# A change to a kernel

A Trainium2 kernel in Tile. Each change is traced through the code before it is run; then its result is given, and at the end why.

## The reference

~~~python
import numpy as np
import jax
import jax.numpy as jnp
def _softmax(x, axis=-1):
    return jax.nn.softmax(x, axis=axis)
def _gelu(x):
    return jax.nn.gelu(x, approximate=True)
def _silu(x):
    return jax.nn.silu(x)
def _sigmoid(x):
    return jax.nn.sigmoid(x)
def _layernorm(x, axis=-1, eps=1e-5):
    m = jnp.mean(x, axis=axis, keepdims=True)
    v = jnp.var(x, axis=axis, keepdims=True)
    return (x - m) / jnp.sqrt(v + eps)
def _scatter_add(tgt, idx, src, axis=0):
    return tgt.at[idx].add(src)
def _segment_sum(src, seg, n):
    return jax.ops.segment_sum(src, seg, n)
kernel_name = 'mk_adj_resnorm_d4_adj_128_c5e0f7'
def setup_inputs(seed: int = 0):
    np.random.seed(seed)
    _w = jnp.asarray
    def _rec_inputs():
        import jax
        import jax.numpy as jnp
        _gk = jax.random.key(seed)
        x = -0.003407 + 1.001 * jax.random.normal(jax.random.fold_in(_gk, 1), (3327, 128), jnp.float32)
        _w = (1.0 + jnp.arange(3327, dtype=jnp.float32)) ** -0.5
        _w = _w / _w.mean()
        _pij = jnp.clip(0.00120228 * _w[:, None] * _w[None, :], 0.0, 1.0)
        _a = jax.random.uniform(jax.random.fold_in(_gk, 2), (3327, 3327)) < _pij
        _a = jnp.logical_or(_a, jnp.swapaxes(_a, -1, -2))
        _a = jnp.logical_or(_a, jnp.eye(3327, dtype=bool))
        _af = _a.astype(jnp.float32)
        _af = _af * jax.random.uniform(jax.random.fold_in(_gk, 3), (3327, 3327), jnp.float32, 0.05, 5.06092)
        adj = _af
        return x, adj
    x, adj = _rec_inputs()
    def _L0_gnn_setup():
        import jax, jax.numpy as jnp
        import numpy as np
        N = 1024
        D = 128
        H = 8
        key = jax.random.key(seed)
        ks = jax.random.split(key, 7)
        s = (D * H) ** (-0.5)
        return {'x': jax.random.normal(ks[0], (N, D), dtype=jnp.float32), 'spatial_encoding': jax.random.normal(ks[1], (N, N), dtype=jnp.float32), 'edge_encoding': jax.random.normal(ks[2], (N, N), dtype=jnp.float32), 'Wq': jax.random.normal(ks[3], (D * H, D), dtype=jnp.float32) * s, 'Wk': jax.random.normal(ks[4], (D * H, D), dtype=jnp.float32) * s, 'Wv': jax.random.normal(ks[5], (D * H, D), dtype=jnp.float32) * s, 'Wo': jax.random.normal(ks[6], (D, D * H), dtype=jnp.float32) * s}
    _L0_gnn_all = _L0_gnn_setup()
    _L0_gnn_in = {k: v for k, v in _L0_gnn_all.items() if k in ('Wq', 'Wk', 'Wv', 'Wo', )}
    del _L0_gnn_all
    def _L1_gnn_setup():
        import jax, jax.numpy as jnp
        import numpy as np
        N = 8192
        F_IN = 128
        F_OUT = 128
        key = jax.random.key(seed)
        k1, k2, k3, k4 = jax.random.split(key, 4)
        x = jax.random.normal(k1, (N, F_IN), dtype=jnp.float32)
        adjacency = jax.random.uniform(k2, (N, N), dtype=jnp.float32)
        W = jax.random.normal(k3, (F_OUT, F_IN), dtype=jnp.float32) * (1.0 / np.sqrt(F_IN))
        b = jax.random.normal(k4, (F_OUT,), dtype=jnp.float32) * 0.01
        return {'x': x, 'adjacency': adjacency, 'W': W, 'b': b}
    _L1_gnn_all = _L1_gnn_setup()
    _L1_gnn_in = {k: v for k, v in _L1_gnn_all.items() if k in ('W', 'b', )}
    del _L1_gnn_all
    def _L2_gnn_setup():
        import jax, jax.numpy as jnp
        import numpy as np
        N = 16384
        IN_DIM = 128
        OUT_DIM = 128
        def _message(X, A, W):
            deg = jnp.sum(A, axis=1, keepdims=True)
            A_norm = A / jnp.where(deg > 0, deg, 1.0)
            return A_norm @ X @ W
        key = jax.random.key(seed)
        k1, k2, k3, k4 = jax.random.split(key, 4)
        X = jax.random.normal(k1, (N, IN_DIM), dtype=jnp.float32)
        A = jax.random.uniform(k2, (N, N), dtype=jnp.float32)
        W_in = jax.random.normal(k3, (IN_DIM, OUT_DIM), dtype=jnp.float32) / np.sqrt(IN_DIM)
        W_out = jax.random.normal(k4, (IN_DIM, OUT_DIM), dtype=jnp.float32) / np.sqrt(IN_DIM)
        return {'X': X, 'A': A, 'W_in': W_in, 'W_out': W_out}
    _L2_gnn_all = _L2_gnn_setup()
    _L2_gnn_in = {k: v for k, v in _L2_gnn_all.items() if k in ('W_in', 'W_out', )}
    del _L2_gnn_all
    def _L3_gnn_setup():
        import jax, jax.numpy as jnp
        import numpy as np
        N = 16384
        F_IN = 128
        F_OUT = 128
        key = jax.random.key(seed)
        k1, k2, k3, k4 = jax.random.split(key, 4)
        x = jax.random.normal(k1, (N, F_IN), dtype=jnp.float32)
        adj = jax.random.uniform(k2, (N, N), dtype=jnp.float32)
        bound = 1.0 / np.sqrt(2 * F_IN)
        W = jax.random.uniform(k3, (F_OUT, 2 * F_IN), minval=-bound, maxval=bound, dtype=jnp.float32)
        b = jax.random.uniform(k4, (F_OUT,), minval=-bound, maxval=bound, dtype=jnp.float32)
        return {'x': x, 'adj': adj, 'W': W, 'b': b}
    _L3_gnn_all = _L3_gnn_setup()
    _L3_gnn_in = {k: v for k, v in _L3_gnn_all.items() if k in ('W', 'b', )}
    del _L3_gnn_all
    return {
        "x": x,
        "adj": adj,
        "L0_gnn_Wq": _L0_gnn_in["Wq"],
        "L0_gnn_Wk": _L0_gnn_in["Wk"],
        "L0_gnn_Wv": _L0_gnn_in["Wv"],
        "L0_gnn_Wo": _L0_gnn_in["Wo"],
        "L1_gnn_W": _L1_gnn_in["W"],
        "L1_gnn_b": _L1_gnn_in["b"],
        "L2_gnn_W_in": _L2_gnn_in["W_in"],
        "L2_gnn_W_out": _L2_gnn_in["W_out"],
        "L3_gnn_W": _L3_gnn_in["W"],
        "L3_gnn_b": _L3_gnn_in["b"],
    }
def reference(x, adj, L0_gnn_Wq, L0_gnn_Wk, L0_gnn_Wv, L0_gnn_Wo, L1_gnn_W, L1_gnn_b, L2_gnn_W_in, L2_gnn_W_out, L3_gnn_W, L3_gnn_b):
    import jax
    import jax.numpy as jnp
    def _L0_gnn_ref(x, spatial_encoding, edge_encoding, Wq, Wk, Wv, Wo):
        import jax, jax.numpy as jnp
        import numpy as np
        N = 1024
        D = 128
        H = 8
        n, d = x.shape
        h = Wq.shape[0] // d
        scale = d ** (-0.5)
        q = (x @ Wq.T).reshape(d, n, h)
        k = (x @ Wk.T).reshape(d, n, h)
        v = (x @ Wv.T).reshape(d, n, h)
        a = jnp.einsum('dnh,dmh->dnm', q, k) * scale
        a = a + spatial_encoding + edge_encoding
        a = jax.nn.softmax(a, axis=2)
        out = jnp.einsum('dnm,dmh->dnh', a, v)
        out = out.reshape(n, h * d)
        return out @ Wo.T
    def _L1_gnn_ref(x, adjacency, W, b):
        import jax, jax.numpy as jnp
        import numpy as np
        N = 8192
        F_IN = 128
        F_OUT = 128
        a_hat = adjacency + jnp.eye(adjacency.shape[0], dtype=adjacency.dtype)
        dinv = jnp.sum(a_hat, axis=1) ** (-0.5)
        a_norm = dinv[:, None] * a_hat * dinv[None, :]
        support = x @ W.T + b
        return a_norm @ support
    def _L2_gnn_ref(X, A, W_in, W_out):
        import jax, jax.numpy as jnp
        import numpy as np
        N = 16384
        IN_DIM = 128
        OUT_DIM = 128
        def _message(X, A, W):
            deg = jnp.sum(A, axis=1, keepdims=True)
            A_norm = A / jnp.where(deg > 0, deg, 1.0)
            return A_norm @ X @ W
        X_in = _message(X, A, W_in)
        X_out = _message(X, A.T, W_out)
        return X_in + X_out
    def _L3_gnn_ref(x, adj, W, b):
        import jax, jax.numpy as jnp
        import numpy as np
        N = 16384
        F_IN = 128
        F_OUT = 128
        neigh = adj @ x
        W_self = W[:, :F_IN]
        W_neigh = W[:, F_IN:]
        return x @ W_self.T + neigh @ W_neigh.T + b
    x = _layernorm(x + _L0_gnn_ref(x, adj, adj, L0_gnn_Wq, L0_gnn_Wk, L0_gnn_Wv, L0_gnn_Wo), axis=-1)
    x = _layernorm(x + _L1_gnn_ref(x, adj, L1_gnn_W, L1_gnn_b), axis=-1)
    x = _layernorm(x + _L2_gnn_ref(x, adj, L2_gnn_W_in, L2_gnn_W_out), axis=-1)
    x = _layernorm(x + _L3_gnn_ref(x, adj, L3_gnn_W, L3_gnn_b), axis=-1)
    return x
~~~

## The kernel

This version passes the check below. Parts that the changes do not touch are left out, as marked.

~~~python
import math
from contextlib import ExitStack
import concourse.bass as bass
import concourse.tile as tile
from concourse import mybir
from concourse.bass import ds
from concourse.masks import make_identity
from concourse._compat import with_exitstack
F32 = mybir.dt.float32
F32R = mybir.dt.float32r
I32 = mybir.dt.int32
AF = mybir.ActivationFunctionType
ALU = mybir.AluOpType
AX = mybir.AxisListType
PSUM = bass.MemoryType.PSUM
DRAM = bass.MemoryType.DRAM
P = 128
GROUP = 4
PACK = 3
SUPER = 512
PIECE = 256
# ... lines 22 to 30 left out
BT = 9
# ... lines 32 to 34 left out
def kernel_body(ctx: ExitStack, tc: tile.TileContext, x, adj, wq, wk, wv, wo,
                            w1, b1, w2_in, w2_out, w3, b3, out):
    nc = tc.nc
    N, D = x.shape
    HD = wq.shape[0]
    H = HD // D
    T = (N + P - 1) // P
    NP = T * P
    assert D == P and NP == N + 1 and D % (GROUP * UNROLL) == 0 and H == 8
    SCALE = D ** -0.5
    A1 = H + 1
    SLOTS = D * N
    RS = SLOTS + 512
    NU = (N + SUPER - 1) // SUPER
    NPC = NP // PIECE
    NHG = D // GROUP
    KBS = [(0, 7), (7, 7), (14, 6), (20, 6)]
    assert KBS[-1][0] + KBS[-1][1] == T
    def tokens(t):
        return P - 1 if t == T - 1 else P
    def load_rows(eng, sb, dram, t):
        for a, n in spans(tokens(t)):
            eng.dma_start(out=sb[a:a + n, :], in_=dram[t * P + a:t * P + a + n, :])
    def store_rows(eng, dram, sb, t):
        for a, n in spans(tokens(t)):
            eng.dma_start(out=dram[t * P + a:t * P + a + n, :], in_=sb[a:a + n, :])
    def flat_ap(dram, at, pattern):
        f = dram.rearrange("r c -> (r c)")
        if isinstance(at, int):
            base = f[at:at + 1]
        else:
            base = f[ds(at, 1)]
        return bass.AP(base.tensor, base.offset, pattern)
    const = ctx.enter_context(tc.tile_pool(name="const", bufs=1))
    scratch = ctx.enter_context(tc.tile_pool(name="scratch", bufs=1, space=DRAM))
    ident = const.tile([P, P], F32, name="ident")
    make_identity(nc, ident)
    ones_row = const.tile([1, P], F32, name="ones_row")
    nc.gpsimd.memset(ones_row, 1.0)
    eps = const.tile([P, 1], F32, name="eps")
# ... lines 75 to 81 stand in the diff
    lead_s = [scratch.tile([2, SUPER], F32, name=f"lead_s{u}") for u in range(NU)]
    klead_s = scratch.tile([4 * H, 4 * P], F32, name="klead_s")
    w1T_s = scratch.tile([P, D], F32, name="w1T_s")
    w3T_s = scratch.tile([P, 2 * D], F32, name="w3T_s")
    woT_s = scratch.tile([P, HD], F32, name="woT_s")
    rowsum = const.tile([P, T], F32, name="rowsum")
    colsum = const.tile([P, T], F32, name="colsum")
    flag = const.tile([P, 1], I32, name="flag")
    rsum = const.tile([P, NU, 4], F32, name="rsum")
    csum = const.tile([P, NP // 32], F32, name="csum")
    def copy(i, dst, src):
        if i % 2:
            nc.scalar.copy(dst, src)
        else:
            nc.vector.tensor_copy(dst, src)
    def load_transposed(pool, psum, w, name):
# ... lines 98 to 101 left out
        for i in range(c // P):
            for a in range(r // P):
                ps = psum.tile([P, P], F32, tag="w_ps", name="w_ps")
                nc.tensor.transpose(ps, raw[:, a, i * P:(i + 1) * P], ident)
                copy(a, wT[:, i, a * P:(a + 1) * P], ps)
        return wT
    def load_by_h(pool, psum, w, name):
        raw = pool.tile([P, H, D], F32, tag="w_raw", name=f"{name}_raw")
        nc.sync.dma_start(out=raw, in_=w.rearrange("(j h) c -> j h c", h=H))
        wT = pool.tile([P, HD], F32, name=name)
        for h in range(H):
            ps = psum.tile([P, P], F32, tag="w_ps", name="w_ps")
            nc.tensor.transpose(ps, raw[:, h, :], ident)
            copy(h, wT[:, h * P:(h + 1) * P], ps)
        return wT
    def piece_load(pool, u, c):
        ai = pool.tile([P, 4, PIECE], F32, name="ai")
        w = min(PIECE, N - c * PIECE)
        rows = min(SUPER, N - u * SUPER)
        if rows < SUPER:
            nc.gpsimd.memset(ai, 0.0)
        elif w < PIECE:
            nc.gpsimd.memset(ai[:, :, w:PIECE], 0.0)
        for i in range(4):
            left = max(0, min(P, rows - i * P))
            at = (u * SUPER + i * P) * N + c * PIECE
            full = left // 32
            if full:
                nc.sync.dma_start(out=ai[32 * i:32 * i + 32, 0:full, 0:w],
                                  in_=flat_ap(adj, at, [[N, 32], [32 * N, full], [1, w]]))
            rest = left - 32 * full
            if rest:
                nc.sync.dma_start(out=ai[32 * i:32 * i + rest, full, 0:w],
                                  in_=flat_ap(adj, at + 32 * full * N, [[N, rest], [1, w]]))
        return ai
    maxima, sums = {}, {}
    def piece_work(pool, u, c, ai):
        nj = PIECE // 32
        w = min(PIECE, N - c * PIECE)
        at = pool.tile([P, nj, 4, 32], F32, name="at")
        nc.vector.transpose(at.rearrange("p j t b -> p t j b"), ai.rearrange("p t (j a) -> p t j a", a=32))
        yield at
        if c == 0:
            maxima[u] = pool.tile([P, 4, NPC], F32, name="pmax")
            sums[u] = pool.tile([P, 4, NPC], F32, name="psum")
        nc.vector.tensor_reduce(maxima[u][:, :, c], ai[:, :, 0:w], AX.X, ALU.max)
        yield at
# ... lines 149 to 161 stand in the diff
            t = 4 * u + i
            if t < T:
                for q in range(4):
                    nc.gpsimd.dma_start(
                        out=flat_ap(adjT_s, (t * P + 32 * q) * NP + c * PIECE, [[NP, 32], [P, ns], [1, P]]),
# ... lines 167 to 184 stand in the diff
            base = u * SUPER
            n = min(SUPER, N - base)
# ... lines 187 to 193 stand in the diff
            if rest:
                nc.gpsimd.memset(xr[96:P], 0.0)
            for a, n in ([(0, P)] if full == P else [(0, 112), (112, full - 112)]):
                nc.sync.dma_start(out=xr[a:a + n, 0:R, :],
                                  in_=flat_ap(x, (base + R * a) * D, [[R * D, n], [1, R * D]]))
# ... lines 199 to 208 stand in the diff
            for a, n, k in ([(0, P, R)] if full == P else [(0, 112, R), (112, full - 112, R), (full, 1, rest)]):
                eng.dma_start(out=flat_ap(dram, row * width + (base + R * a) * D, [[R * D, n], [width, H], [1, k * D]]),
                              in_=sb[a:a + n, :, 0:k, :].rearrange("p h r j -> p h (r j)"))
        def products(u, r, w):
            pp = pps.tile([P, HD], F32, tag="pp", name="pp")
# ... lines 214 to 274 stand in the diff
        nc.gpsimd.dma_start(out=w3T_s, in_=w3T.rearrange("p a b -> p (a b)"))
        wo_raw = pw.tile([P, HD], F32, tag="w_raw", name="wo_raw")
        nc.sync.dma_start(out=wo_raw, in_=wo)
        woT = pw.tile([P, HD], F32, name="woT")
        for h in range(H):
            ps = ppw.tile([P, P], F32, tag="w_ps", name="w_ps")
            nc.tensor.transpose(ps, wo_raw.rearrange("p (j h) -> p h j", h=H)[:, h, :], ident)
# ... lines 282 to 289 stand in the diff
        nc.vector.tensor_tensor(bound, topall[:, 0:1], topall[:, 1:2], ALU.mult)
        nc.vector.tensor_scalar(bound, bound, QK_SAFE / H / 1.001, None, ALU.is_gt)
        nc.vector.tensor_copy(flag, bound)
        zero = pw.tile([4 * H, 512], F32, name="zero")
        nc.vector.memset(zero, 0.0)
        one = pw.tile([1, 512], F32, name="one")
        nc.vector.memset(one, 1.0)
        nc.sync.dma_start(out=klead_s, in_=zero)
        for row in (0, 2 * H):
            nc.sync.dma_start(out=klead_s[row:row + 1, :], in_=one)
        nc.sync.dma_start(out=k_s[:, SLOTS:RS], in_=zero[0:2 * H, :])
    def attention():
        with tc.tile_pool(name="acc", bufs=1) as accp, tc.tile_pool(name="kq", bufs=3) as kq, \
                tc.tile_pool(name="ed", bufs=1) as ed, tc.tile_pool(name="ex", bufs=1) as ex, \
                tc.tile_pool(name="pe2", bufs=1) as pe, \
                tc.tile_pool(name="psc", bufs=1, space=PSUM) as psc:
# ... lines 306 to 309 left out
            for vp in v_pads:
                nc.gpsimd.memset(vp, 0.0)
                nc.gpsimd.memset(vp[:, 32:].rearrange("p (x c) -> p x c", c=32)[:, :, H:A1], 1.0)
            sc = [psc.tile([P, n, 512], F32, name=f"sc{i}") for i, n in enumerate((3, 2, 2))]
            o = psc.tile([P, 512], F32, name="o")
            subs = [(j, min(P, CW - j)) for j in range(0, CW, P)]
            blocks = [(min(c, N - CW), kb) for c in range(0, N, CW) for kb in range(len(KBS))]
            groups = [(b, g) for b in range(len(blocks)) for g in range(NHG)]
            steps = [(b, d) for b in range(len(blocks)) for d in range(D)]
            def load_edges(b):
                c0, kb = blocks[b]
                k0, nt = KBS[kb]
                w = min(nt * P, N - k0 * P)
                e = ed.tile([P, len(subs), 7 * P], F32, name="e_in")
                if w < nt * P:
                    nc.gpsimd.memset(e[:, :, w:nt * P], 0.0)
                nf = CW // P
                nc.sync.dma_start(out=e[:, 0:nf, 0:w],
                                  in_=flat_ap(adj, c0 * N + k0 * P, [[N, P], [P * N, nf], [1, w]]))
                nc.sync.dma_start(out=e[0:CW - nf * P, nf, 0:w],
                                  in_=flat_ap(adj, c0 * N + (nf * P * N + k0 * P), [[N, CW - nf * P], [1, w]]))
# ... lines 331 to 334 left out
            def load_heads(b, g):
                c0, kb = blocks[b]
                k0, nt = KBS[kb]
                ns = [(nt + 1) // 2, nt // 2]
# ... lines 339 to 343 left out
                for row, a, n in ((0, 0, 16), (16, H, H), (24, 0, H)):
                    nc.sync.dma_start(out=qf[row:row + n],
                                      in_=flat_ap(q_s, a * RS + c0 + d * N, [[RS, n], [N, GROUP], [1, CW]]))
                for back in range(2):
                    j = 1 if back and g == 0 else 0
                    for rg in range(2):
                        for u in range(2):
                            row = 64 * rg + 32 * back + 16 * u
                            nc.sync.dma_start(
                                out=kf[row:row + 16, j:, 0:ns[rg] * P],
                                in_=flat_ap(k_s, (d + j - back) * N + (k0 + (ns[0] if rg else 0)) * P,
                                            [[RS, 16], [N, GROUP - j], [1, ns[rg] * P]]))
                if g == 0:
                    for rg in range(2):
                        nc.sync.dma_start(out=kf[64 * rg + 32:64 * rg + 64, 0, 0:ns[rg] * P],
                                          in_=klead_s[:, 0:ns[rg] * P])
                    nc.vector.memset(qf[32:64, 0], 0.0)
                    u = c0 // SUPER
                    cut = min(CW, (u + 1) * SUPER - c0)
                    for uu, a, n in ((u, 0, cut), (u + 1, cut, CW - cut)):
                        for row, part in ((0, 0), (8, 1), (16, 1), (24, 0)):
                            if n:
                                nc.sync.dma_start(
                                    out=qf[32 + row:33 + row, 0, a:a + n],
                                    in_=flat_ap(lead_s[uu], part * SUPER + c0 + a - uu * SUPER, [[SUPER, 1], [1, n]]))
                return kt, qt
            def copy_queries(b, g):
# ... lines 371 to 373 left out
                return [(0.9, None, lambda: nc.vector.tensor_scalar(qt[32:64, 1:], qf[0:32, 0:GROUP - 1], -1.0, None, ALU.mult)),
                        (0.4, None, lambda: nc.vector.tensor_scalar(qt[32:64, 0], before, -1.0, None, ALU.mult)),
                        (1.2, None, lambda: nc.vector.tensor_copy(qt[64:128], qf[0:64]))]
            def tile_at(nt, i):
                return (i % 2, i // 2, (i // 2) + ((nt + 1) // 2 if i % 2 else 0))
            def load_values(b, g):
                k0, nt = KBS[blocks[b][1]]
                if g % 2 == 0:
                    pairs[b, g // 2] = kq.tile([P, 2, 7 * 32], F32, name="vs", bufs=2)
                    nc.sync.dma_start(out=pairs[b, g // 2].rearrange("p a c -> p (a c)")[:, 0:2 * nt * 32],
                                      in_=flat_ap(v_img, k0 * HD + g * nt * 32, [[T * HD, P], [1, 2 * nt * 32]]))
                vs = pairs[b, g // 2].rearrange("p a c -> p (a c)")[:, g % 2 * nt * 32:(g % 2 + 1) * nt * 32]
                vp = v_pads[(b * NHG + g) % 3]
                nc.gpsimd.tensor_copy(
                    vp[:, 32:32 + nt * GROUP * 32].rearrange("p (x c) -> p x c", c=32)[:, :, 0:H],
# ... lines 389 to 395 stand in the diff
                    u, c = pieces.pop(0)
                    loaded.append((u, c, piece_load(pe, u, c)))
                if n % PACE == 6 and worked:
                    piece_store(pe, *worked.pop(0))
            def background_work(n):
                if n % PACE == 3 and loaded:
                    u, c, ai = loaded.pop(0)
                    steps = piece_work(pe, u, c, ai)
                    worked.append((u, c, next(steps)))
                    next(steps)
                    clock[1] += 2.4
                    turning.append(steps)
                if n % PACE == 5 and turning:
                    clock[1] += 2.4
                    for _ in turning.pop():
                        pass
            def prepare(b, d):
                n = b * NHG + d // GROUP
                if d % GROUP == 0:
                    while any(of is None for _, of, _ in vec):
# ... lines 416 to 420 left out
                    while stores:
# ... lines 422 to 428 left out
            def vector_exp(e, x, of):
# ... lines 430 to 432 left out
                nc.vector.tensor_scalar(y, x, -58 * math.log(2.0), 2 / math.log(2.0), ALU.max, ALU.mult)
                vec.append((0.7, of, lambda: nc.vector.tensor_scalar(t, y, ROUND, None, ALU.add)))
                vec.append((1.2, of, lambda: nc.vector.scalar_tensor_tensor(y, t, ROUND, y, ALU.subtract, ALU.subtract)))
                vec.append((0.7, of, lambda: nc.vector.tensor_scalar(ti, ti, 23, MANTISSA, ALU.logical_shift_left,
                                                                 ALU.bitwise_or)))
                for i, a in enumerate(POLY):
                    vec.append((1.2, of, lambda i=i, a=a: nc.vector.scalar_tensor_tensor(
                        e, e if i else y, a, t if i == len(POLY) - 1 else y, ALU.add, ALU.mult)))
            clock = [0.0, 0.0]
            def vector_work(b):
                while vec and clock[1] < clock[0]:
# ... lines 444 to 446 left out
                clock[0] += 0.95 if KBS[blocks[b][1]][1] == 7 else 0.84
                clock[1] = max(clock[1], clock[0] - 1)
            def exponents(b, d, si):
                kb = blocks[b][1]
                nt = KBS[kb][1]
# ... lines 452 to 477 left out
            def weigh(b, g, r):
                k0, nt = KBS[blocks[b][1]]
# ... lines 480 to 484 left out
                for j in range(GROUP):
                    c = 32 + (tl * GROUP + j) * 32 - u * A1
                    nc.tensor.matmul(o[32 * j:32 * j + 32, 0:CW], lhsT=values[b, g][:m, c:c + 32],
                                     rhs=es[b, g * GROUP + j, r][:m, :],
                                     start=(r == 0 and u == 0), stop=(r == nt - 1),
                                     skip_group_check=True)
# ... lines 491 to 534 left out
    def wide_attention():
        HEAD = N * H
        ROW = T * H
        def rows(dram, t):
            base = dram[0:1, :]
# ... lines 540 to 542 left out
        def load_rows(eng, sb, dram, t):
            for a, n, src in rows(dram, t):
                eng.dma_start(out=sb[a:a + n, :], in_=src)
# ... lines 546 to 548 left out
        q_s = scratch.tile([NP, HD], F32, name="wq_s")
        k_s = scratch.tile([NP, HD], F32, name="wk_s")
# ... lines 551 to 555 left out
        with tc.tile_pool(name="wpw", bufs=1) as pw, tc.tile_pool(name="wpa", bufs=2) as pa, \
                tc.tile_pool(name="wppw", bufs=2, space=PSUM) as ppw, \
                tc.tile_pool(name="wpps", bufs=3, space=PSUM) as pps:
            wqT = load_transposed(pw, ppw, wq, "wqT")
            wkT = load_transposed(pw, ppw, wk, "wkT")
            wvT = load_transposed(pw, ppw, wv, "wvT")
# ... lines 562 to 566 left out
            for t in range(T):
# ... lines 568 to 578 left out
                for s0 in range(0, T, 4):
                    ns = min(4, T - s0)
                    ps = pps.tile([P, 4, P], F32, tag="ps", name="tr")
# ... lines 582 to 585 left out
                ps = pps.tile([P, 4, P], F32, tag="ps", name="xtr")
                nc.tensor.transpose(ps[:, 0, :n], xt[:n, :], ident[:n, :n])
                xT = pa.tile([P, P], F32, name="xT")
                nc.scalar.copy(xT[:, :n], ps[:, 0, :n])
                for w, s in ((wqT, q_s), (wkT, k_s), (wvT, v_s)):
                    pr = pa.tile([P, HD], F32, tag="pr", name="pr", bufs=3)
                    for c in range(0, HD, 512):
                        pp = pps.tile([P, 512], F32, tag="pp", name="pp")
# ... lines 594 to 600 left out
        def head_window(s, g, skip, width):
            flat = s.rearrange("r c -> (r c)")
            at = flat[ds(g * (GROUP * HEAD) + skip, 1)]
            return bass.AP(at.tensor, at.offset, [[ROW, P], [HEAD, GROUP], [1, width]])
        with tc.tile_pool(name="pads", bufs=1) as pads:
# ... lines 606 to 626 left out
            with tc.tile_pool(name="mx", bufs=1) as mx, tc.tile_pool(name="mx2", bufs=2) as mx2, \
                    tc.tile_pool(name="mps", bufs=2, space=PSUM) as mps:
                with tc.For_i(0, D // GROUP, 1) as g:
# ... lines 630 to 662 left out
                    at = delta_s.rearrange("d n -> (d n)")[ds(g * (GROUP * NP), 1)]
                    nc.sync.dma_start(
                        out=bass.AP(at.tensor, at.offset, [[T, P], [NP, GROUP], [1, T]]), in_=dl)
            with tc.tile_pool(name="edge", bufs=1) as edge, tc.tile_pool(name="st", bufs=2) as st, \
                    tc.tile_pool(name="ex", bufs=5) as ex, \
                    tc.tile_pool(name="ps_s", bufs=2, space=PSUM) as ps_s, \
                    tc.tile_pool(name="ps_o", bufs=1, space=PSUM) as ps_o, \
                    tc.tile_pool(name="ps_t", bufs=2, space=PSUM) as ps_t:
# ... lines 671 to 674 left out
                for t0 in range(0, T, BT):
                    nt = min(BT, T - t0)
# ... lines 677 to 685 left out
                    def attend(g, u):
# ... lines 687 to 693 left out
                        at = delta_s.rearrange("d n -> (d n)")[ds(g * (GROUP * NP) + t0, 1)]
# ... lines 695 to 710 left out
                        for ci, (c, w) in enumerate(chunks):
# ... lines 712 to 749 left out
                            pv = ps.rearrange("p t (j h) -> p j t h", h=32)[:, :, 0:w, :]
# ... lines 751 to 756 left out
                        pieces = [(0, P, nt)] if t0 + nt < T else [(0, 112, nt), (112, 15, nt), (P - 1, 1, nt - 1)]
                        for a, n, k in pieces:
                            at = oflat[ds(g * (GROUP * HEAD) + (a * ROW + t0 * H), 1)]
# ... lines 760 to 765 left out
        with tc.tile_pool(name="wcv", bufs=2) as wcv:
            for t in range(T):
# ... lines 768 to 774 left out
                for a, k in spans(n):
                    nc.sync.dma_start(out=flat_ap(o_s, (t * P + a) * D, [[D, k], [SLOTS, A1], [1, D]]),
                                      in_=oo[a:a + k])
    attention()
    wide = nc.values_load(flag[0:1, 0:1], min_val=0, max_val=1)
    with tc.If(wide > 0):
        wide_attention()
    act = ctx.enter_context(tc.tile_pool(name="act", bufs=1))
    small = ctx.enter_context(tc.tile_pool(name="small", bufs=4))
    big = ctx.enter_context(tc.tile_pool(name="big", bufs=5))
    work = ctx.enter_context(tc.tile_pool(name="work", bufs=3))
    banks = ctx.enter_context(tc.tile_pool(name="banks", bufs=1, space=PSUM))
    xs = [act.tile([P, T, D], F32, name=f"x{i}") for i in range(2)]
# ... lines 788 to 792 left out
    w1T, w2, w3T, woT = (act.tile([P, w], F32, name=f"tw{i}") for i, w in enumerate((D, 2 * D, 2 * D, HD)))
    for sb, dram in ((w1T, w1T_s), (w3T, w3T_s), (woT, woT_s)):
        nc.scalar.dma_start(out=sb, in_=dram)
# ... lines 796 to 806 left out
    nc.vector.tensor_tensor(pick, ident[:, 0:32], ident[:, 32:64], ALU.add)
    nc.vector.tensor_tensor(pick, pick, ident[:, 64:96], ALU.add)
    nc.vector.tensor_tensor(pick, pick, ident[:, 96:128], ALU.add)
    ps = bank(7)
    nc.tensor.matmul(ps[0:32, 0:NP // 32], lhsT=pick, rhs=csum, start=True, stop=True)
    for q in range(4):
        nc.vector.tensor_copy(colsum[32 * q:32 * q + 32, :],
                              ps[0:32, 0:NP // 32].rearrange("a (s q) -> a q s", q=4)[:, q, :])
    dinv = act.tile([P, T], F32, name="dinv")
    nc.vector.tensor_scalar(dinv, rowsum, 1.0, None, ALU.add)
    nc.scalar.activation(dinv, dinv, AF.Sqrt)
    nc.vector.reciprocal(dinv, dinv)
    def inverse_degree(deg, name):
        pos = act.tile([P, T], F32, name=f"{name}_pos")
        nc.vector.tensor_scalar(pos, deg, 0.0, None, ALU.is_gt)
        inv = act.tile([P, T], F32, name=name)
        nc.vector.tensor_tensor(inv, deg, pos, ALU.mult)
        nc.vector.tensor_scalar(pos, pos, -1.0, 1.0, ALU.mult, ALU.add)
        nc.vector.tensor_tensor(inv, inv, pos, ALU.add)
        nc.vector.reciprocal(inv, inv)
# ... lines 827 to 833 stand in the diff
        nc.vector.bn_aggr(mv[:n, :], st6[:n, :])
# ... lines 835 to 841 stand in the diff
        ps = bank(b)
        nc.tensor.transpose(ps[:, :n], src[:n, t, :], ident[:n, :n])
        xTs[t] = work.tile([P, P], F32, name="xT")
        nc.scalar.copy(xTs[t][:, :n], ps[:, :n])
    def project(t, w, bias, b):
        n = tokens(t)
        ps = bank(b)
        nc.tensor.matmul(ps[:n, 0:w.shape[-1]], lhsT=xTs[t][:, :n], rhs=w, start=True, stop=bias is None)
        if bias is not None:
            nc.tensor.matmul(ps[:n, 0:D], lhsT=ones_row[:, :n], rhs=bias, start=False, stop=True)
        return ps
    def gather(t, y, col, b, meanwhile=()):
        n = tokens(t)
        todo = list(meanwhile)
        e = big.tile([P, T, P], F32, tag="big", name="eT")
        nc.sync.dma_start(out=e.rearrange("p s n -> p (s n)"), in_=adjT_s[t * P:(t + 1) * P, :])
        ps = bank(b)
        for s in range(T):
            while todo and todo[0][0] <= s:
                todo.pop(0)[1]()
            m = tokens(s)
# ... lines 863 to 868 left out
    def divide(t):
        n = tokens(t)
        o = work.tile([P, A1, D], F32, name="o")
        for a, k in spans(n):
            nc.sync.dma_start(out=o[a:a + k], in_=flat_ap(o_s, (t * P + a) * D, [[D, k], [SLOTS, A1], [1, D]]))
# ... lines 874 to 876 left out
        nc.gpsimd.tensor_tensor(ons[t][:n], o[:n, 0:H, :], rec[:n, :].unsqueeze(1).to_broadcast([n, H, D]), ALU.mult)
    def heads_turned(t):
        n = tokens(t)
        oTs[t] = work.tile([P, H, P], F32, name="oT")
        for c in range(0, H, 4):
            ps = bank(c // 4).rearrange("p (c n) -> p c n", n=P)
            for i in range(4):
                nc.tensor.transpose(ps[:, i, :n], ons[t][:n, c + i, :], ident[:n, :n])
            nc.scalar.copy(oTs[t][:, c:c + 4, :n], ps[:, :, :n])
    def outputs(t):
        n = tokens(t)
        xt = work.tile([P, D], F32, name="xt0")
        load_rows(nc.sync, xt, x, t)
        ps = bank(2 + t % 2)
        for c in range(H):
            nc.tensor.matmul(ps[:n, 0:D], lhsT=oTs[t][:, c, :n], rhs=woT[:, c * D:(c + 1) * D],
# ... lines 893 to 899 stand in the diff
        nc.scalar.mul(y1[:n, t, :], ps[:n, 0:D], dinv[:n, t:t + 1])
    def messages(t):
        n = tokens(t)
        ps = project(t, w2, None, 5)
        nc.scalar.copy(y2[:n, t, :], ps[:n, 0:2 * D])
    def last_inputs(t):
        n = tokens(t)
        ps = project(t, w3T, b3_sb, 5)
        nc.vector.tensor_tensor(xs[1][:n, t, :], ps[:n, 0:D], xs[0][:n, t, :], ALU.add)
        nc.scalar.copy(y3[:n, t, :], ps[:n, D:2 * D])
    with tc.manual_schedule(engines={mybir.EngineType.PE, mybir.EngineType.SP}):
        def stage0(t):
            if t < T:
                heads_turned(t)
            if 1 <= t <= T:
                outputs(t - 1)
            if 3 <= t <= T + 2:
                turn(xs[0], t - 3, 4)
# ... lines 918 to 922 left out
        def after(src, t, finish):
            return [(12, lambda: turn(src, t, 4)), (19, lambda: finish(t))] if t >= 0 else []
        for t in range(T):
            n = tokens(t)
            ps = gather(t, y1, 0, 6 + t % 2,
                        after(xs[1], t - 1, messages) if t else
# ... lines 929 to 932 left out
            nc.vector.scalar_tensor_tensor(h[:n, :], z[:n, :], dinv[:n, t:t + 1], xs[0][:n, t, :],
                                           ALU.mult, ALU.add)
            norm(n, h[:n, :], xs[1][:n, t, :])
        backT = act.tile([P, NP], F32, name="backT")
        cols = [(c, min(512, N - c)) for c in range(0, N, 512)]
        order = [6, 0, 1, 2, 3, 4, 5]
        acc = {}
        for t in range(T):
            n = tokens(t)
            a = big.tile([P, T * P], F32, tag="big", name="a2")
            load_rows(nc.sync, a[:, 0:N], adj, t)
            for i, (c, w) in enumerate(cols):
                if t == 0 and i == 3:
                    turn(xs[1], T - 1, 4)
# ... lines 947 to 999 left out
~~~

## The check

Each version is built for the chip and then run in the instruction-level simulator with its race detector on. The run must end, and the outputs must be finite and agree with the reference within bounds. A version can fail by a data race, a semaphore race, a deadlock, NaN or inf, wrong values, a read of memory that it has not written, or a refusal by the build. The simulator fills memory that was never written with NaN and refuses most reads of bytes that still belong to an earlier tile. Tile gives a tile its slot at its first write; tiles of one tag take their slots in the order in which the code first writes them, while other ready work may be reordered; a deadlock over slots is found when the kernel is built. The race detector takes semaphore waits and drains, with what follows from them, as order. Queue order serves between TensorE's matmuls and transposes, except in the row-tile case below; on another engine it does not order a compute instruction's write after an earlier compute instruction's read, whatever the distance. It also counts as data races, when nothing orders them, two engines on one PSUM bank and 32-partition quadrant, reads included; two matmuls from different row tiles of one tiling mode into one bank and quadrant; and two Pool instructions in which different Q7 cores both read or both write the same 16 partitions, the cores being counted from each operand's start partition. A wait on an engine's compute instruction covers its earlier compute instructions. Most reads of SBUF or PSUM bytes last written under another tensor's name are refused, padding included.

## Change 1, to the kernel above

~~~diff
--- before.py
+++ after.py
@@ -75,7 +75,6 @@
     nc.gpsimd.memset(eps, EPS)
     q_s = scratch.tile([2 * H, RS], F32, name="q_s")
     k_s = scratch.tile([2 * H, RS], F32, name="k_s")
-    vT_s = scratch.tile([H, SLOTS], F32, name="vT_s")
     v_img = scratch.tile([P, T * HD], F32, name="v_img")
     o_s = scratch.tile([A1, SLOTS], F32, name="o_s")
     adjT_s = scratch.tile([T * P, T * P], F32, name="adjT_s")
@@ -149,13 +148,22 @@
         nc.vector.tensor_reduce(sums[u][:, :, c], ai[:, :, 0:w], AX.X, ALU.add)
         yield at
         part = csum[:, c * nj:(c + 1) * nj]
-        if u == 0:
+        if u == 1:
             nc.vector.tensor_reduce(part, at.rearrange("p j t b -> p j (t b)"), AX.X, ALU.add)
         else:
             cs = pool.tile([P, nj], F32, name="cs")
             nc.vector.tensor_reduce(cs, at.rearrange("p j t b -> p j (t b)"), AX.X, ALU.add)
             nc.vector.tensor_tensor(part, part, cs, ALU.add)
         yield at
+    def store_tops(pool, u, top, n):
+        hi = pool.tile([P, 4], F32R, name="rhi")
+        nc.vector.tensor_copy(hi, top)
+        lo = pool.tile([P, 4], F32R, name="rlo")
+        nc.vector.tensor_tensor(lo, top, hi.bitcast(F32), ALU.subtract)
+        for row, sb in enumerate((hi, lo)):
+            for i in range(P // n):
+                nc.gpsimd.dma_start(out=flat_ap(lead_s[u], row * SUPER + i * P, [[1, n], [n, 4]]),
+                                    in_=sb[n * i:n * i + n, :].bitcast(F32))
     def piece_store(pool, u, c, at):
         ns = PIECE // P
         for i in range(4):
@@ -167,18 +175,11 @@
                         in_=at[32 * i:32 * i + 32].rearrange("a (s q) t b -> a q s (t b)", q=4)[:, q])
         if c == NPC - 1:
             nc.vector.tensor_reduce(rsum[:, u, :], sums[u], AX.X, ALU.add)
-            top = pool.tile([P, 4], F32, name="rtop")
-            nc.vector.tensor_reduce(top, maxima[u], AX.X, ALU.max)
-            hi = pool.tile([P, 4], F32R, name="rhi")
-            nc.vector.tensor_copy(hi, top)
-            lo = pool.tile([P, 4], F32R, name="rlo")
-            nc.vector.tensor_tensor(lo, top, hi.bitcast(F32), ALU.subtract)
-            for row, sb in enumerate((hi, lo)):
-                for i in range(4):
-                    nc.gpsimd.dma_start(out=flat_ap(lead_s[u], row * SUPER + i * P, [[1, 32], [32, 4]]),
-                                        in_=sb[32 * i:32 * i + 32, :].bitcast(F32))
+            if u:
+                top = pool.tile([P, 4], F32, name="rtop")
+                nc.vector.tensor_reduce(top, maxima[u], AX.X, ALU.max)
+                store_tops(pool, u, top, 32)
     with tc.tile_pool(name="pw", bufs=1) as pw, tc.tile_pool(name="pa", bufs=2) as pa, \
-            tc.tile_pool(name="pe", bufs=2) as pe, \
             tc.tile_pool(name="ppw", bufs=1, space=PSUM) as ppw, \
             tc.tile_pool(name="pps", bufs=2, space=PSUM) as pps:
         def spread(u):
@@ -187,7 +188,8 @@
             R = (n + P - 1) // P
             return base, R, n // R, n % R
         xT = pw.tile([P, NU, 4, P], F32, name="xT")
-        wvT = load_by_h(pw, ppw, wv, "wvT")
+        xN = pw.tile([P, NU * SUPER], F32, name="xN")
+        wqT = load_by_h(pw, ppw, wq, "wqT")
         for u in range(NU):
             base, R, full, rest = spread(u)
             xr = pa.tile([P, 4, D], F32, name="xr")
@@ -199,10 +201,14 @@
             if rest:
                 nc.sync.dma_start(out=xr[full:full + 1, 0:rest, :],
                                   in_=flat_ap(x, (base + R * full) * D, [[D, 1], [1, rest * D]]))
-            ps = pps.tile([P, 4, P], F32, tag="ps", name="xtr")
+            ps = pps.tile([P, 4, P], F32, tag="ps", bufs=3, name="xtr")
             for r in range(R):
                 nc.tensor.transpose(ps[:, r, :], xr[:, r, :], ident)
-            copy(u, xT[:, u, 0:R, :], ps[:, 0:R, :])
+            nc.vector.tensor_copy(xT[:, u, 0:R, :], ps[:, 0:R, :])
+            nc.scalar.copy(xN[:, base:base + R * P].rearrange("c (p r) -> c r p", r=R), ps[:, 0:R, :])
+            if u == 0:
+                wkT = load_by_h(pw, ppw, wk, "wkT")
+                wvT = load_by_h(pw, ppw, wv, "wvT")
         def store_slots(eng, dram, row, u, sb):
             base, R, full, rest = spread(u)
             width = dram.shape[1]
@@ -214,61 +220,74 @@
             for c in range(0, HD, 512):
                 nc.tensor.matmul(pp[:, c:c + 512], lhsT=xT[:, u, r, :], rhs=w[:, c:c + 512], start=True, stop=True)
             return pp.rearrange("p (h j) -> p h j", h=H)
+        top_q = pw.tile([P, NU], F32, name="top_q")
+        top_k = pw.tile([P, NU], F32, name="top_k")
+        turn = pw.tile([P, 3 * P], F32, name="turn")
+        nc.gpsimd.memset(turn, 0.0)
+        nc.gpsimd.tensor_copy(turn[:, P:2 * P], ident)
+        vp, vo = {}, {}
+        def values_projected(u):
+            n = spread(u)[1] * P
+            vp[u] = pa.tile([P, H, SUPER], F32, name="vp")
+            for h in range(H):
+                ps = pps.tile([P, SUPER], F32, tag="ps", bufs=3, name="pv")
+                nc.tensor.matmul(ps[:, 0:n], lhsT=wvT[:, h * D:(h + 1) * D], rhs=xN[:, u * SUPER:u * SUPER + n],
+                                 start=True, stop=True)
+                copy(h, vp[u][:, h, 0:n], ps[:, 0:n])
+        def values_turned(d):
+            g, i = d // 16, d % 16
+            if i == 0:
+                vo[g] = pa.tile([P, 4, T, 32], F32, tag="wide", name="vo")
+            ps = pps.tile([P, 2, H, T], F32, tag="ps", bufs=3, name="vtr")
+            for k in range(2):
+                q, r = (d + k) * N // D, (d + k) * N % D
+                for wrap in range(2 if r else 1):
+                    at = q + wrap
+                    while at < q + wrap + T:
+                        u = at // SUPER
+                        n = min(q + wrap + T, (u + 1) * SUPER) - at
+                        s = at - q - wrap
+                        first = (0 if wrap else P) + r
+                        nc.tensor.matmul(ps[:, k, :, s:s + n], lhsT=turn[:, first:first + P],
+                                         rhs=vp[u][:, :, at - u * SUPER:at - u * SUPER + n],
+                                         start=(wrap == 0), stop=(wrap == 1 or r == 0), skip_group_check=True)
+                        at += n
+            copy(d // 2, vo[g][:, i // 4, :, i % 4 * H:(i % 4 + 2) * H].rearrange("p s (k h) -> p k h s", k=2), ps)
+            if i == 14:
+                for k0, nt in KBS:
+                    w = nt * 32
+                    nc.scalar.dma_start(out=flat_ap(v_img, k0 * HD + g * 4 * w, [[T * HD, P], [w, 4], [1, w]]),
+                                        in_=vo[g][:, :, k0:k0 + nt, :].rearrange("p g s c -> p g (s c)"))
+        def split(u, w, s, top, f):
+            hi = pa.tile([P, H, 4, D], F32R, tag="hi", name="hi")
+            lo = pa.tile([P, H, 4, D], F32R, tag="lo", name="lo")
+            R = spread(u)[1]
+            for r in range(R):
+                pp = products(u, r, w)
+                nc.scalar.activation(hi[:, :, r, :], pp, AF.Copy, scale=f)
+                nc.vector.scalar_tensor_tensor(lo[:, :, r, :], pp, f, hi[:, :, r, :].bitcast(F32),
+                                               ALU.mult, ALU.subtract)
+            nc.vector.tensor_reduce(top[:, u:u + 1], hi[:, :, 0:R, :].bitcast(F32), AX.XYZ, ALU.max,
+                                    apply_absolute_value=True)
+            store_slots(nc.gpsimd, s, 0, u, hi.bitcast(F32))
+            store_slots(nc.gpsimd, s, H, u, lo.bitcast(F32))
+        tops = pw.tile([P, 4], F32, name="tops")
+        d = 0
         for u in range(NU):
-            pv = pa.tile([P, H, 4, D], F32, tag="hi", name="pv")
-            for r in range(spread(u)[1]):
-                copy(u + r, pv[:, :, r, :], products(u, r, wvT))
-            store_slots(nc.gpsimd, vT_s, 0, u, pv)
-        wqT = load_by_h(pw, ppw, wq, "wqT")
-        wkT = load_by_h(pw, ppw, wk, "wkT")
-        top_q = pw.tile([P, NU, 4], F32, name="top_q")
-        top_k = pw.tile([P, NU, 4], F32, name="top_k")
-        nc.gpsimd.memset(top_q, 0.0)
-        nc.gpsimd.memset(top_k, 0.0)
-        def values_turned(g):
-            vt = pa.tile([P, N], F32, name="vt")
-            nc.sync.dma_start(out=vt, in_=flat_ap(vT_s, g * 16 * N, [[N, 16], [SLOTS, H], [1, N]]))
-            vo = pa.tile([P, 4 * T * 32], F32, name="vo")
-            nc.gpsimd.memset(vo[96:P, :], 0.0)
-            i = 0
-            for k0, nt in KBS:
-                vb = vo[:, 4 * 32 * k0:4 * 32 * (k0 + nt)].rearrange("p (g s c) -> p s g c", g=4, c=32)
-                for s0 in range(0, nt, 4):
-                    ns = min(4, nt - s0)
-                    ps = pps.tile([P, 4, P], F32, tag="ps", name="vtr")
-                    for j in range(ns):
-                        m = tokens(k0 + s0 + j)
-                        nc.tensor.transpose(ps[:m, j, :], vt[:, (k0 + s0 + j) * P:(k0 + s0 + j) * P + m], ident)
-                    m = tokens(k0 + s0 + ns - 1)
-                    for b, e in ([(0, ns)] if m == P else [(0, ns - 1), (ns - 1, ns)]):
-                        if b < e:
-                            mm = tokens(k0 + s0 + e - 1)
-                            copy(i, vb[:mm, s0 + b:s0 + e], ps[:mm, b:e, :].rearrange("p s (g c) -> p s g c", g=4))
-                    i += 1
-                w = nt * 32
-                nc.scalar.dma_start(
-                    out=flat_ap(v_img, k0 * HD + g * 4 * w, [[T * HD, P], [w, 4], [1, w]]),
-                    in_=vo[:, 4 * 32 * k0:4 * 32 * (k0 + nt)].rearrange("p (g c) -> p g c", g=4))
-        for u in range(NU):
-            for w, s, top, f in ((wqT, q_s, top_q, SCALE / 2), (wkT, k_s, top_k, 1.0)):
-                hi = pa.tile([P, H, 4, D], F32R, tag="hi", name="hi")
-                lo = pa.tile([P, H, 4, D], F32R, tag="lo", name="lo")
-                for r in range(spread(u)[1]):
-                    pp = products(u, r, w)
-                    nc.scalar.activation(hi[:, :, r, :], pp, AF.Copy, scale=f)
-                    nc.vector.scalar_tensor_tensor(lo[:, :, r, :], pp, f, hi[:, :, r, :].bitcast(F32),
-                                                   ALU.mult, ALU.subtract)
-                    nc.vector.tensor_reduce(top[:, u, r:r + 1], hi[:, :, r, :].bitcast(F32), AX.XY, ALU.max,
-                                            apply_absolute_value=True)
-                store_slots(nc.gpsimd, s, 0, u, hi.bitcast(F32))
-                store_slots(nc.gpsimd, s, H, u, lo.bitcast(F32))
-            values_turned(u)
-            for c in range(2 * u, min(2 * u + 2, NPC)):
-                for at in piece_work(pe, 0, c, piece_load(pe, 0, c)):
-                    pass
-                piece_store(pe, 0, c, at)
-        for g in range(NU, D // 16):
-            values_turned(g)
+            split(u, wqT, q_s, top_q, SCALE / 2)
+            split(u, wkT, k_s, top_k, 1.0)
+            values_projected(u)
+            last = u * SUPER + spread(u)[1] * P
+            while d < D and (d + 1) * N // D + T < last:
+                values_turned(d)
+                d += 2
+            if 1 <= u <= 4:
+                ar = pa.tile([P, NP], F32, tag="wide", name="ar")
+                load_rows(nc.sync, ar[:, 0:N], adj, u - 1)
+                nc.vector.tensor_reduce(tops[:, u - 1:u], ar[:, 0:N], AX.X, ALU.max)
+            if u == 4:
+                store_tops(pw, 0, tops, P)
+        assert d == D
         w1T = load_transposed(pw, ppw, w1, "w1T")
         nc.gpsimd.dma_start(out=w1T_s, in_=w1T.rearrange("p a b -> p (a b)"))
         w3T = load_transposed(pw, ppw, w3, "w3T")
@@ -282,8 +301,8 @@
             copy(h, woT[:, h * D:(h + 1) * D], ps)
         nc.gpsimd.dma_start(out=woT_s, in_=woT)
         top = pw.tile([P, 2], F32, name="top")
-        nc.vector.tensor_reduce(top[:, 0:1], top_q, AX.XY, ALU.max)
-        nc.vector.tensor_reduce(top[:, 1:2], top_k, AX.XY, ALU.max)
+        nc.vector.tensor_reduce(top[:, 0:1], top_q, AX.X, ALU.max)
+        nc.vector.tensor_reduce(top[:, 1:2], top_k, AX.X, ALU.max)
         topall = pw.tile([P, 2], F32, name="topall")
         nc.gpsimd.partition_all_reduce(topall, top, P, bass.bass_isa.ReduceOp.max)
         bound = pw.tile([P, 1], F32, name="bound")
@@ -389,7 +408,7 @@
                     vs.rearrange("p (x c) -> p x c", c=H))
                 return vp
             heads, values, pairs, edges, es, stores = {}, {}, {}, {}, {}, []
-            pieces = [(u, c) for u in range(1, NU) for c in range(NPC)]
+            pieces = [(u, c) for u in [*range(1, NU), 0] for c in range(NPC)]
             loaded, worked, turning = [], [], []
             def background(n):
                 if n % PACE == 0 and pieces:
@@ -827,7 +846,7 @@
         return inv
     inv_row = inverse_degree(rowsum, "inv_row")
     inv_col = inverse_degree(colsum, "inv_col")
-    def norm(n, h, dst):
+    def norm(n, h, dst, on_scalar=False):
         st6 = small.tile([P, 6], F32, name="st6")
         nc.vector.bn_stats(st6[:n, :], h)
         mv = small.tile([P, 2], F32, name="mv")
@@ -835,7 +854,12 @@
         rstd = small.tile([P, 1], F32, name="rstd")
         nc.scalar.activation(rstd[:n, :], mv[:n, 1:2], AF.Sqrt, bias=eps[:n, :])
         nc.vector.reciprocal(rstd[:n, :], rstd[:n, :])
-        nc.vector.tensor_scalar(dst, h, mv[:n, 0:1], rstd[:n, :], ALU.subtract, ALU.mult)
+        if on_scalar:
+            off = small.tile([P, 1], F32, name="off")
+            nc.vector.tensor_scalar(off[:n, :], mv[:n, 0:1], rstd[:n, :], -1.0, ALU.mult, ALU.mult)
+            nc.scalar.activation(dst, h, AF.Identity, bias=off[:n, :], scale=rstd[:n, :])
+        else:
+            nc.vector.tensor_scalar(dst, h, mv[:n, 0:1], rstd[:n, :], ALU.subtract, ALU.mult)
     xTs = {}
     def turn(src, t, b):
         n = tokens(t)
@@ -893,7 +917,7 @@
                              start=(c == 0), stop=(c == H - 1))
         h = work.tile([P, D], F32, name="h0")
         nc.vector.tensor_tensor(h[:n, :], ps[:n, 0:D], xt[:n, :], ALU.add)
-        norm(n, h[:n, :], xs[0][:n, t, :])
+        norm(n, h[:n, :], xs[0][:n, t, :], True)
     def support(t):
         n = tokens(t)
         ps = project(t, w1T, b1_sb, 5)
~~~

### Trace

1. The hunks, in order.
- The DRAM scratch `vT_s` is removed.
- `piece_work`: the first write of `csum` moves from `u == 0` to `u == 1`. `store_tops` is new and writes `lead_s[u]`.
- `piece_store`: row maxima are stored only `if u`.
- Pool `pe` leaves the preamble.
- `xN` [P, 3584] is new in `pw`, and `wqT` loads first.
- Tag "ps" gets `bufs=3`. The single `copy(u, ...)` becomes a VectorE copy into `xT` and a ScalarE copy into `xN`, both from `ps`. `wkT` and `wvT` load at u = 0.
- The value path is rewritten: `turn`, `vp`, `vo` (tag "wide"), `values_projected`, `values_turned`, `split`, `tops`, `ar` (tag "wide").
- `top_q` and `top_k` become [P, NU] and are reduced over `AX.X`.
- `pieces` puts u = 0 last.
- `norm` gains a ScalarE form, used in `outputs`.

2. Constants. N = 3327, T = 26, NP = 3328, NU = 7, NPC = 13. `spread(0..5)` gives R = 4, full = 128, rest = 0. `spread(6)` gives base 3072, n = 255, R = 2, full = 127, rest = 1.

3. PSUM banks. `ppw` holds "w_ps": 1 bank. "pp" is [P, 1024] fp32, 2 banks, times 2 bufs: 4 banks. "ps" has shapes [P,4,128], [P,512] and [P,2,8,26], at most 2048 bytes per partition: 1 bank times 3. The total is 1 + 4 + 3 = 8, which is all the banks and no more.

4. SBUF per partition. In `pw`: `xT` 14336, `xN` 14336, three weights 12288, "w_raw" 4096, `turn` 1536, `w1T` 512, `w3T` 1024, `woT` 4096, `zero` and `one` 4096, about 56 KiB. In `pa`, two bufs each: `xr` 4096, "hi" 32768, "lo" 32768, `vp` 32768, "wide" 2 × 13312 = 26624, about 126 KiB. With `const` the total is near 185 KiB, more than 20 KiB under the 208 KiB that the Trainium skill, "SBUF — State Buffer", gives as usable.

5. Do the two readers of `xtr` collide? `nc.vector.tensor_copy(xT[:, u, 0:R, :], ps[:, 0:R, :])` and `nc.scalar.copy(xN[...], ps[:, 0:R, :])` read the same bank on all four quadrants. The Trainium skill, "PSUM — Partial Sum Buffer", says a ScalarE read and a VectorE read of one bank and quadrant at once raise a collision. Neither copy depends on the other through data. The order comes from Tile, which serializes any two engines on one bank within a single tile. The passing code leans on this in `last_inputs`, where `nc.vector.tensor_tensor(..., ps[:n, 0:D], ...)` and `nc.scalar.copy(y3..., ps[:n, D:2 * D])` read one bank with no data link. Both copies here name the one tile `ps`, so the tracker covers them.

6. Layout of `xN`. `xr[p, r]` is token base + R·p + r. The view `"c (p r) -> c r p"` puts it at column base + p·R + r, so `xN` is in token order. For u = 6 the columns are 3072 to 3327. Column 3327 comes from `xr[127, 1]`, zeroed by `memset(xr[96:P], 0.0)`. `values_projected(6)` reads n = 256 columns, exactly those written.

7. Which element does `values_turned` fetch? The reference reshape makes head d, position m equal to slot d·N + m, at token slot // 128 and lane slot % 128. `load_by_h` orders columns as (h, j), so `vp[u][j, h, token]` is that element. For key tile s and partition p the slot is d·N + 128s + p: lane r + p of token q + s, or lane r + p − 128 of token q + s + 1. `turn[k, c]` is 1 at c = P + k. With `first = P + r` the output p takes k = r + p. With `first = r` it takes k = r + p − 128. Both match. The largest slice end is 128 + 127 + 128 = 383, inside 384.

8. Index ranges. d = 0, k = 0: q = 0, r = 0, one matmul, tokens 0 to 25. k = 1: q = 25, r = 127, tokens 25 to 50, then 26 to 51. Head 127: 127 · 3327 = 422529, q = 3301, r = 1, the wrap reads up to token 3327, column 255 of `vp[6]`, which is written. The guard for d = 126 is 3301 + 26 = 3327 < 3328, so `d == D` holds. The guard bounds the last token read below `last`.

9. Are two `vp` slots enough? After u = 0 the loop stops at the first d with (d+1)·N // D + 26 ≥ 512: d = 16 gives 441 + 26 = 467, d = 18 gives 493 + 26 = 519. So d = 18 runs at u = 1 and starts at token 467 in `vp[0]`. In general a deferred pair starts within about 52 tokens of the boundary, so only `vp[u-1]` and `vp[u]` are read, and `vp[u+1]` is written after them in code order.

10. Written-bits, in a split case. Head 19: 19 · 3327 = 63213, q = 493, r = 109. Wrap 0 issues s = 0..18 from `vp[0]` with `start=True`, then s = 19..25 from `vp[1]`, again with `start=(wrap == 0)` true. The same skill page states that a first matmul clears the bits of the whole 2 KiB bank on the quadrants it writes, whichever bytes it writes, and that a later matmul without the flag overwrites where the bit is clear. The tile is one bank and M = 128. So the second start clears the bits of columns s = 0..18.

11. Following it. Wrap 1 begins at token 494 with `start=False`: n = 18, s = 0..17, bits clear, so it overwrites. It yields zero for p < 128 − 109 = 19 and the wrapped values above. The wrap 0 values on partitions 0..18 are lost for key tiles 0..17. The next piece, s = 18..25, overwrites s = 18 as well and adds correctly on 19..25. Matmuls complete in program order, so this happens on every schedule. Head 19 has zero values for 19 · 19 = 361 keys.

12. Other boundaries. Head 39: q = 1013, r = 89, split at s = 11, 39 partitions × 11 tiles lost. Head 59: q = 1533, r = 69, 3 tiles × 59. Head 78: 259506, q = 2027, r = 50, 21 tiles × 78 partitions, about half the keys. Head 98: q = 2547, r = 30, 13 tiles × 98. Head 118: 392586, q = 3067, r = 10, 5 tiles × 118. The k = 1 start does not harm k = 0, whose group is complete. All bytes are written, so the result is finite. Each head feeds about 26 output rows, and the diagonal edge weight of up to e^10 makes single keys dominant, so the error is not averaged away.

13. Tag "wide", two slots. Write order: `vo[0]` (done at d = 14), `vo[1]` (d = 16 at u = 0, done at u = 1), `vo[2]` (d = 32..36 at u = 1), `ar`. At each `ar` one `vo` is open and the other slot's tile has had all its readers issued. `ar` is freed by its reduce. No cycle forms.

14. `lead_s[0]`. `tops[p, i]` is the maximum of row 128i + p. With n = P the pattern `[[1, 128], [128, 4]]` writes offset p + 128i, matching. All four columns are written by u = 4. `csum` is first written by u = 1, the first in `pieces`. Whether the background loop drains 91 pieces instead of 78 depends on lines left out.

15. `norm`: h·rstd − mean·rstd equals the old form, and `off` is written before the activation reads it. `top[:, u:u + 1]` is written for all seven u.

16. Weighing. Banks, space and slots close. The double read in step 5 is closed by Tile's bank tracking. A build refusal of the strided matmul output is possible but not shown. The fault of steps 10 to 12 is certain and finite, so the forecast is wrong values.

Verdict before the run: it gives wrong values (chance of passing: 6 in 100).

### Result

The version gave wrong values.

~~~text
output 0 (3327, 128): relative error 2.225e-02 (under 2e-2 is asked for); farthest at (345, 1): 0.18106240034103394 for -0.32110244035720825
~~~

## Trying a fix

Steps 10 to 12 found this fault: `start=(wrap == 0)` starts again inside a split group of `values_turned`. The finite relative error 2.225e-02 over output 0 fits heads 19, 39, 59, 78, 98 and 118; later adjacency products can carry it to (345, 1).

~~~diff
--- before.py
+++ after.py
@@ -251,5 +251,5 @@
                         nc.tensor.matmul(ps[:, k, :, s:s + n], lhsT=turn[:, first:first + P],
                                          rhs=vp[u][:, :, at - u * SUPER:at - u * SUPER + n],
-                                         start=(wrap == 0), stop=(wrap == 1 or r == 0), skip_group_check=True)
+                                         start=(wrap == 0 and at == q), stop=(wrap == 1 or r == 0), skip_group_check=True)
                         at += n
             copy(d // 2, vo[g][:, i // 4, :, i % 4 * H:(i % 4 + 2) * H].rearrange("p s (k h) -> p k h s", k=2), ps)
~~~

Only the first matmul for each `k` now clears the bank's bits. A second wrap 0 piece has disjoint columns whose bits are still clear, so it overwrites; every wrap 1 piece then adds. The clear at k = 1 falls after k = 0 is complete. Banks, slots and instruction counts stay the same. The remaining risk is a second numerical fault, perhaps in a left-out line, hidden by the small error; the other layouts recount correctly. Chance of passing: 91 in 100.

The patched version passed the check.

The pass confirms that the repeated start was the only fault that this check could see; a chip run was not made. The patch cures it. It adds no order, takes nothing of the change back, and no other printed place needs the same mending. How the error reached row 345 was not traced by any run.

## Why change 1 failed

The deciding rule is from the Trainium skill, "PSUM — Partial Sum Buffer": a first matmul clears the written-bits of the whole bank on the quadrants it writes, and a later matmul without the flag overwrites where a bit is clear. Before the change `values_turned` used only transposes, one per slice of the bank, and added nothing to any of them, so a clear could lose no value. A chip would be harmed too, silently.

The trace in hindsight. Steps 10 to 12 decided it. The lost counts recount as 361, 429, 177, 1638, 1274 and 590, together 4469 of 128 × 3327 = 425856 value slots, about 1%. The patched version differs only in the `start` flag, so its pass settles, for the simulator, the double read of step 5, the slots of steps 9 and 13, the strided output of step 16, and the draining of 91 pieces, which step 14 left to left-out lines.

To carry over. Where a loop splits one accumulation into several matmuls over column ranges of one PSUM bank, list every matmul with `start` set in issue order, including trips that cross a chunk boundary. Any start in that bank that names other columns, writes the same 32-partition quadrants, and falls between a column's first write and its later add, makes that add overwrite what was written before.
